# A change to a kernel

A Trainium2 kernel in raw Bass. Each change is traced through the code before it is run; then its result is given, and at the end why.

## The inputs

From the reference program:

~~~python
kernel_name = 'mk_gps_d2_gnn_r32_fb1e00'
~~~

The reference program's inputs, by name, type and shape:

~~~text
x: float32 [625, 512]
src: int32 [10000]
dst: int32 [10000]
L0_gnn_t0: float32 [1]
L0_gnn_mw1_0: float32 [512, 1024]
L0_gnn_mb1_0: float32 [1024]
L0_gnn_mlg_0: float32 [1024]
L0_gnn_mlb_0: float32 [1024]
L0_gnn_mw2_0: float32 [1024, 512]
L0_gnn_mb2_0: float32 [512]
L0_gnn_t1: float32 [1]
L0_gnn_mw1_1: float32 [512, 1024]
L0_gnn_mb1_1: float32 [1024]
L0_gnn_mlg_1: float32 [1024]
L0_gnn_mlb_1: float32 [1024]
L0_gnn_mw2_1: float32 [1024, 512]
L0_gnn_mb2_1: float32 [512]
L0_gnn_t2: float32 [1]
L0_gnn_mw1_2: float32 [512, 1024]
L0_gnn_mb1_2: float32 [1024]
L0_gnn_mlg_2: float32 [1024]
L0_gnn_mlb_2: float32 [1024]
L0_gnn_mw2_2: float32 [1024, 512]
L0_gnn_mb2_2: float32 [512]
L0_gnn_lng_1: float32 [512]
L0_gnn_lnb_1: float32 [512]
L0_gnn_lng_2: float32 [512]
L0_gnn_lnb_2: float32 [512]
L0_gnn_cw: float32 [1536, 512]
L0_gnn_cb: float32 [512]
L0_mix_qkv_w: float32 [512, 1536]
L0_mix_qkv_b: float32 [1536]
L0_mix_ln_g: float32 [512]
L0_mix_ln_b: float32 [512]
L0_mix_out_w: float32 [512, 512]
L0_mix_out_b: float32 [512]
L0_ffn_Wg: float32 [512, 8]
L0_ffn_W1: float32 [8, 512, 64]
L0_ffn_b1: float32 [8, 64]
L0_ffn_W2: float32 [8, 64, 512]
L0_ffn_b2: float32 [8, 512]
L1_gnn_W_e: float32 [8, 512, 64]
L1_gnn_W_r: float32 [8, 512, 64]
L1_gnn_a: float32 [8, 320]
L1_mix_W_qkv: float32 [1536, 512]
L1_mix_b_qkv: float32 [1536]
L1_mix_W_out: float32 [512, 512]
L1_mix_b_out: float32 [512]
L1_ffn_Wg: float32 [512, 8]
L1_ffn_bg: float32 [8]
L1_ffn_W1: float32 [8, 512, 64]
L1_ffn_b1: float32 [8, 64]
L1_ffn_W2: float32 [8, 64, 512]
L1_ffn_b2: float32 [8, 512]
L1_ffn_Ws1: float32 [512, 64]
L1_ffn_bs1: float32 [64]
L1_ffn_Ws2: float32 [64, 512]
L1_ffn_bs2: float32 [512]
~~~

## The kernel

This version passes the check below. Parts that the changes do not touch are left out, as marked.

~~~python
from contextlib import ExitStack
import concourse.bass as bass
from concourse import mybir
F32 = mybir.dt.float32
F16 = mybir.dt.float16
F32R = mybir.dt.float32r
I32 = mybir.dt.int32
U32 = mybir.dt.uint32
ALU = mybir.AluOpType
ACT = mybir.ActivationFunctionType
AX_X = mybir.AxisListType.X
RMAX = bass.bass_isa.ReduceOp.max
N, E, D = 625, 10000, 512
P = 125
NT = N // P
ET = E // P
KC = D // 128
HID = 2 * D
HC = HID // 128
H, HD = 8, 64
LAYERS = 3
ONE_HOTS = 8
TURNS = ET // 2
GATHERS = 4
SCORES = 8
HX = HD + 2
# ... lines 27 to 29 left out
HALF = 2 * ((N + 3) // 4)
# ... lines 31 to 45 left out
WIDE = 96
WP = D + WIDE
HW = 4 * WIDE
ROWS = [("mb1_0", HID), ("mb1_1", HID), ("mb1_2", HID), ("mb2_0", D), ("mb2_1", D), ("mb2_2", D),
        ("lng_1", D), ("lnb_1", D), ("lng_2", D), ("lnb_2", D), ("qkv_b", 3 * D), ("out_b", D),
        ("cb", D), ("f0_b1", D), ("v_b", D), ("b_out", D), ("f1_b", WX), ("a_abs", D),
        ("a_src", D), ("a_dst", D), ("a_dif", D), ("t", LAYERS)]
COLS = [("mlg_0", HC), ("mlb_0", HC), ("mlg_1", HC), ("mlb_1", HC), ("mlg_2", HC), ("mlb_2", HC),
        ("ln_g", KC), ("ln_b", KC), ("q_b", KC), ("k_b", KC), ("a_prd", KC), ("a_difT", KC)]
def offsets(parts):
    at, out = 0, {}
    for name, n in parts:
        out[name] = (at, n)
        at += n
# ... lines 60 to 74 stand in the diff
    jobs = [(("xnT", 0, i), "act") for i in range(NT)]
    jobs += [((name, i), "dve") for name in ("qk", "v") for i in range(NT)]
    for l in range(LAYERS):
        for j in range(KC):
            jobs += [(("den", l, j), "dve"), (("num", l, j), "dve")]
        if l == 0:
            jobs += [(("kv",), "dve")] + [(("u", l, i), "dve") for i in range(EARLY)]
            jobs += lagged(lambda i: [(("qfT", i), "act")], lambda i: [(("mo", i), "dve")],
                           lambda i: [(("moT", i), "act")], lambda i: [(("mw", i), "dve")])
        jobs += lagged(lambda i: [(("u", l, i), "dve")] if l or i >= EARLY else [],
                       lambda i: [(("gT", l, i), "act")],
                       lambda i: [(("y", l, i), "dve")])
        jobs += [(("yT", l, i), "act") for i in range(NT)]
        jobs += lagged(lambda i: [(("cw", l, i), "dve")], lambda i: [],
                       lambda i: [(("xnT", 1, i), "act")] if l + 1 == LAYERS else [])
# ... lines 90 to 98 stand in the diff
            if e in turns:
                jobs += [((name, turns.index(e)) if name != "ctx" else (name,), who)]
    for g in range(NT * H + LAG):
        if g < NT * H:
            jobs += [(("pair", g // H, g % H), "dve")]
        if g >= LAG:
            i, h = divmod(g - LAG, H)
            jobs += [(("exT", i, h), "act")]
    jobs += [(("xnT", 3, i), "act") for i in range(NT)]
    jobs += [(("f1", i), "dve") for i in range(NT)]
    jobs += lagged(lambda i: [(("f1T", i), "act")], lambda i: [(("f1o", i), "dve")])
    return jobs
# ... lines 111 to 117 left out
class PsumRing:
    SLOTS = 4
    def __init__(self, ps, filled, emptied):
        self.ps, self.filled_sem, self.emptied_sem = ps, filled, emptied
        self.psum = [ps[:, 1024 * s:1024 * (s + 1)] for s in range(self.SLOTS)]
        self.place, self.nth, count = {}, [], {"act": 0, "dve": 0}
        self.banks, self.before, last = [], [], {}
        for k, (name, who) in enumerate(psum_jobs()):
# ... lines 126 to 141 left out
    def claim(self, pe, name):
        for k in sorted(self.before[self.place[name]]):
            who, n = self.nth[k]
            pe.wait_ge(self.emptied_sem[who], n)
        return self.slot(name)
    def filled(self, last_matmul):
        last_matmul.then_inc(self.filled_sem, 1)
    def wait_filled(self, eng, name):
        eng.wait_ge(self.filled_sem, self.place[name] + 1)
        return self.slot(name)
    def emptied(self, last_read, name):
        last_read.then_inc(self.emptied_sem[self.nth[self.place[name]][0]], 1)
    def wait_emptied(self, eng, name):
        who, n = self.nth[self.place[name]]
        eng.wait_ge(self.emptied_sem[who], n)
# ... lines 157 to 159 left out
    def did(self, ins):
        ins.then_inc(self.sem, 1)
        self.n += 1
        return self.n
    def wait(self, n=None):
        self.eng.wait_ge(self.sem, self.n if n is None else n)
def build_gps(nc, a, out):
    with ExitStack() as ctx:
        with nc.sbuf_tensor("arena", [128, ARENA], F32) as arena:
            pass
        rounded = {}
        for at, end, name in ((0, 13824, None), (13824, 18944, "ex_low"), (18944, 29184, None),
                              (29184, 34304, "high_0"), (34304, 39424, "high_1"),
                              (39424, ARENA, None)):
            rounded[name] = ctx.enter_context(
                nc.sbuf_tensor(name or f"beneath_{at}", [128, end - at], F32R))
        def sb(name, shape, dt=F32):
            return ctx.enter_context(nc.sbuf_tensor(name, shape, dt))
        signals = {}
        def sig(name):
            if name not in signals:
                signals[name] = ctx.enter_context(nc.semaphore(name))
            return signals[name]
        ps = ctx.enter_context(nc.psum_tensor("ps", [128, 4096], F32))
        ring = PsumRing(ps, sig("psum_filled"), {"act": sig("scalar_emptied"),
                                                 "dve": sig("vector_emptied")})
# ... lines 186 to 199 left out
        small = sb("small", [128, 64 * 16])
        xn = sb("xn", [P, NT, D])
        xnT = sb("xnT", [128, KC, N])
        fill = sb("fill", [128, 200])
        prdx = sb("prdx", [128, 3, H])
        def view(at, *shape, parts=128):
            n = 1
            for s in shape:
                n *= s
            v = arena[0:parts, at:at + n]
            if len(shape) == 2:
                v = v.rearrange("p (a b) -> p a b", a=shape[0])
            if len(shape) == 3:
                v = v.rearrange("p (a b c) -> p a b c", a=shape[0], b=shape[1])
            return v
# ... lines 215 to 223 left out
        def row(name, parts=P, lo=0, n=None):
            at, full = ROW_AT[name]
            n = n or full
            return a["rows"][at + lo:at + lo + n].partition_broadcast(parts)
# ... lines 228 to 281 left out
        f0b2 = view(4480, D)
        f0b1r = view(12800, D, parts=P)
        fh = view(13824, NT, D, parts=P)
        fg1 = view(16384, NT, D, parts=P)
# ... lines 286 to 300 stand in the diff
        edge_iota = view(35600, 320, parts=P).bitcast(F16)[:, 0:N]
        minus_ident = view(35920, 64, parts=P).bitcast(F16)[:, 0:P]
        edge_srcf = view(36050, ET, parts=P)
        edge_dstf = view(36130, ET, parts=P)
        edge_iota32 = view(23040, N, parts=P)
        sc = view(9700, SCORES, H)
        wqkv1 = view(25700, KC, 3 * D)
        ek = view(31844, KC, N)
        kn = view(25700, NT, D, parts=P)
        qT = view(0, KC, N)
        v1 = xn[:, :, :]
        wo1 = view(5500, KC, D)
        ctxb = view(2500, KC, 128)
        oT = xnT
# ... lines 315 to 321 left out
        S = view(34300, SCORED, N, parts=P)
# ... lines 323 to 365 left out
        def _(sp):
            def load(dst, src, name):
                sp.dma_start(dst, src).then_inc(sig(name), 16)
# ... lines 369 to 383 left out
            sp.wait_ge(sig("fill_ready"), 1)
# ... lines 385 to 400 left out
            ring.wait_emptied(sp, ("v", NT - 1))
# ... lines 402 to 404 left out
            ring.wait_emptied(sp, ("mw", NT - 1))
# ... lines 406 to 408 left out
            for l in range(1, LAYERS):
                ring.wait_emptied(sp, ("u", l - 1, NT - 1))
                load(w1, w(f"mw1_{l}"), "w1_loaded")
                load(b1r, row(f"mb1_{l}"), "b1_loaded")
                if l > 1:
                    sp.wait_ge(sig("xl_ready"), NT * (l - 1))
                load(lngr, row(f"lng_{l}"), "lng_loaded")
                load(lnbr, row(f"lnb_{l}"), "lng_loaded")
                ring.wait_emptied(sp, ("y", l - 1, NT - 1))
                load(w2, w(f"mw2_{l}"), "w2_loaded")
                load(b2r, row(f"mb2_{l}"), "b2_loaded")
                ring.wait_emptied(sp, ("cw", l - 1, NT - 1))
                load(cw, w("cw")[:, KC * l:KC * (l + 1), :], "cw_loaded")
            ring.wait_emptied(sp, ("u", LAYERS - 1, NT - 1))
            load(f0w1, w("f0_w1"), "f0_loaded")
            ring.wait_emptied(sp, ("num", LAYERS - 1, KC - 1))
            load(f0b1r, row("f0_b1"), "f0_loaded")
            ring.wait_emptied(sp, ("y", LAYERS - 1, NT - 1))
            load(f0w2, w("f0_w2"), "f0_loaded")
# ... lines 428 to 435 stand in the diff
            for i in range(NT):
                sp.wait_ge(sig("hr_copied"), i + 1)
# ... lines 438 to 443 stand in the diff
                return slice(DT // QUARTERS * q, DT // QUARTERS * (q + 1))
            def first_pairs(q):
                load(pt[0][:, quarter(q)], pairs_by_src[0][0:128, quarter(q)], f"first_{q}")
            def first_stage(q):
                load(stage[:, quarter(q)], pairs_by_src[1][0:128, quarter(q)], f"first_{q}")
            ring.wait_emptied(sp, ("oT", KC - 1))
            sp.wait_ge(sig("scattered_0"), 16 * TURNS)
            first_pairs(0)
            first_pairs(1)
            sp.wait_ge(sig("scattered_1"), 16 * TURNS)
# ... lines 454 to 458 left out
            for i in range(1, NT):
                if i == 2:
                    ring.wait_emptied(sp, ("y1", NT - 1))
                if i >= 3:
                    ring.wait_emptied(sp, ("pair", i - 3, H - 1))
                rows = slice(P * i, P * i + 128)
                load(pt[i % 3], pairs_by_src[0][rows, :], f"pairs_loaded_{i % 3}")
                for b in range(2):
                    sp.wait_ge(sig("merged"), H * (i - 1) + 4 * (b + 1))
                    half = slice(DT // 2 * b, DT // 2 * (b + 1))
                    load(stage[:, half], pairs_by_src[1][rows, half], f"stage_loaded_{b}")
            sp.wait_ge(sig("merged"), NT * H)
# ... lines 471 to 474 left out
            for i in range(NT):
                ring.wait_emptied(sp, ("f1o", i))
                load(out[P * i:P * i + 112, :], x[0:112, i, :], "out_stored")
                load(out[P * i + 112:P * (i + 1), :], x[112:P, i, :], "out_stored")
            sp.wait_ge(sig("out_stored"), 32 * NT)
        @block.gpsimd
        def _(pool):
# ... lines 482 to 528 left out
            for i in range(NT):
# ... lines 530 to 534 left out
                pool.tensor_tensor(o, o, b, ALU.mult).then_inc(sig("kf_ready"), 1)
# ... lines 536 to 538 left out
                if l + 1 < LAYERS:
                    largest_exponent(l + 1)
                    leave_exm_low(l + 1)
            rsqrt_ln(2 * NT)
# ... lines 543 to 549 stand in the diff
                                   .rearrange("p (h e) -> p h e", h=H),
                                   ALU.subtract).then_inc(sig("hr_low_ready"), 1)
            pool.wait_ge(sig("table_stored"), 32 * NT)
            pool.wait_ge(sig("pairs_filled"), 16 * 2 * (NP // 128))
# ... lines 554 to 559 left out
            def scatter(g, n):
                t = 2 * g + n
                pool.wait_ge(sig("product_scored" if n else "gather_scored"), g + 1)
                if g:
                    pool.wait_ge(sig(f"scattered_{n}"), 16 * g)
                pool.indirect_dma_start(
                    out=pairs[n], out_offset=bass.IndirectOffsetOnAxis(
# ... lines 567 to 573 stand in the diff
            for g in range(TURNS):
                scatter(g, 0)
                if g + GATHERS < TURNS:
                    gather(g + GATHERS)
                scatter(g, 1)
            for g in range(NT * H + LAG + SUM_LAG + STATS_LAG):
                i, h = divmod(g, H)
                if i < NT:
# ... lines 582 to 587 left out
                    pool.tensor_tensor(Sg, Sg, counts[:, i, 0:N].bitcast(F32),
                                       ALU.mult).then_inc(sig("pair_weighted"), 1)
# ... lines 590 to 600 left out
        def _(pe):
            mm = pe.matmul
            def turn(name, src_of, widths, at_of=None):
                slot = ring.claim(pe, name)
                for k, n in enumerate(widths):
                    at = at_of(k)
                    src = src_of(k)
                    rows = src.shape[0]
                    last = pe.transpose(slot[0:n, at:at + rows], src, ident[0:rows, 0:rows])
                ring.filled(last)
            def product(slot, m, lhsT_of, rhs_of, ks, n, extra=None):
                for lo in range(0, n, 512):
                    hi = min(lo + 512, n)
                    for k in range(ks):
                        last = mm(slot[0:m, lo:hi], lhsT_of(k), rhs_of(k)[:, lo:hi],
                                  start=(k == 0), stop=(k == ks - 1))
                return last
            def halves_product(slot, m, lhsT_of, rhs_of, ks, n):
                at, cut = across_banks(n).start, n // 2
                for lo, hi in ((0, cut), (cut, n)):
                    for k in range(ks):
                        last = mm(slot[0:m, at + lo:at + hi], lhsT_of(k), rhs_of(k)[:, lo:hi],
                                  start=(k == 0), stop=(k == ks - 1))
                return last
            def nodes(t, i):
                return lambda k: t[:, k, P * i:P * (i + 1)]
# ... lines 627 to 632 left out
            for n, (lo, hi) in enumerate(CHUNKS):
# ... lines 634 to 641 left out
                with pe.Fori(lo, hi) as it:
                    for k in range(ONE_HOTS):
# ... lines 644 to 648 left out
                        for i in range(NT):
                            last = mm(ps[0:P, 512 * i:512 * i + HALF],
# ... lines 651 to 653 left out
                        last.then_inc(sig("one_hots_used"), 1)
# ... lines 655 to 657 left out
            for i in range(NT):
                ring.wait_emptied(pe, ("xnT", 0, i))
# ... lines 660 to 666 left out
            def keys_with_values():
# ... lines 668 to 670 left out
                for h in range(H):
                    at = head_at(h)
                    for i in range(NT):
                        v0 = (HD + 1) * (H * i + h)
                        last = mm(slot[:, at:at + WIDE], kf[:, i, 128 * h:128 * (h + 1)],
# ... lines 676 to 678 left out
            def mix0():
# ... lines 680 to 683 left out
                def attend(i):
# ... lines 685 to 687 left out
                    for h in range(H):
                        at = head_at(h)
                        last = mm(slot[0:P, at:at + WIDE], qfT[:, i % 2, P * h:P * (h + 1)],
# ... lines 691 to 703 left out
            for l in range(LAYERS):
# ... lines 705 to 708 left out
                for j in range(KC):
                    for n, (name, low) in enumerate((("den", ex_low), ("num", exm_low))):
                        slot = ring.claim(pe, (name, l, j))
                        for b in range(2):
                            for part in (high[l][:, n], low):
                                for i in range(NT):
                                    last = mm(slot[:, 512 * b:512 * b + HALF],
# ... lines 716 to 724 left out
                def widen(i):
                    slot = ring.claim(pe, ("u", l, i))
                    for k in range(KC):
                        if i == 0:
                            pe.wait_ge(sig("hT_ready"), KC * l + k + 1)
                        for lo in range(0, HID, 512):
                            last = mm(slot[0:P, lo:lo + 512], nodes(hT, i)(k),
# ... lines 732 to 763 left out
            for i in range(NT):
                slot = ring.claim(pe, ("f0", i))
                ring.wait_emptied(pe, ("xnT", 1, i))
                ring.filled(halves_product(slot, P, nodes(xnT, i), lambda k: f0w1[:, k, :], KC, WP))
# ... lines 768 to 771 left out
            def out_f0(i):
                slot = ring.claim(pe, ("f0o", i))
                ring.wait_emptied(pe, ("f0T", i))
                for k in range(KC):
                    mm(slot[0:P, 0:D], fT[:, i % 2, P * k:P * (k + 1)], f0w2[:, k, :],
                       start=(k == 0), stop=False)
                ring.filled(mm(slot[0:P, 0:D], twos[:, :], f0b2, start=False, stop=True))
# ... lines 779 to 787 stand in the diff
                if e:
                    pe.wait_ge(sig("hotsT_ready"), e)
                for i in range(NT):
                    last = mm(turned[0:P, 128 * i:128 * i + P],
                              edge_hots[e % 2][:, 1, P * i:P * (i + 1)],
                              minus_ident, start=True, stop=True)
                last.then_inc(sig("edge_turned"), 1)
            def edge_product(e):
# ... lines 796 to 799 left out
                for part in (hr_high, hr_low):
                    for i in range(NT):
                        last = mm(product_at[0:P, at:at + D], hotsT[e % 2][:, i, :],
# ... lines 803 to 808 stand in the diff
                    slot, 128, lambda k: wqkv1[:, k, lo + 128 * j:lo + 128 * (j + 1)],
                    lambda k: xnT[:, k, :], KC, N))
            def value(i):
                slot = ring.claim(pe, ("v1", i))
                ring.filled(product(slot, P, nodes(xnT, i), lambda k: wqkv1[:, k, 2 * D:], KC, D))
            def key_turned(j):
                pe.wait_ge(sig("ek_ready"), j + 1)
                turn(("kn", j), lambda k: ek[:, j, P * k:P * (k + 1)], [P] * NT, lambda k: 128 * k)
            def context():
                slot = ring.claim(pe, ("ctx",))
                ring.wait_emptied(pe, ("kn", KC - 1))
                ring.wait_emptied(pe, ("v1", NT - 1))
                for j in range(KC):
                    for i in range(NT):
                        last = mm(slot[:, 128 * j:128 * (j + 1)], kn[:, i, 128 * j:128 * (j + 1)],
                                  v1[:, i, 128 * j:128 * (j + 1)], start=(i == 0),
                                  stop=(i == NT - 1), skip_group_check=True)
                ring.filled(last)
            def attended(j):
                ring.wait_emptied(pe, ("ctx",))
                slot = ring.claim(pe, ("oT", j))
                ring.filled(halves_product(slot, 128, lambda k: ctxb[:, j, :],
                                           lambda k: qT[:, j, :], 1, N))
            def mix1_project(i):
                ring.wait_emptied(pe, ("oT", KC - 1))
# ... lines 834 to 842 stand in the diff
                if e + 1 < TURNS:
# ... lines 844 to 849 stand in the diff
                    key_or_query("qT", 0, QUERIES.index(e))
                if e in VALUES:
                    value(VALUES.index(e))
                if e in KEYS_TURNED:
                    key_turned(KEYS_TURNED.index(e))
                if e == CONTEXT:
                    context()
                if e in ATTENDED:
# ... lines 858 to 863 stand in the diff
            pe.wait_ge(sig("gather_scored"), TURNS)
            pe.wait_ge(sig("product_scored"), TURNS)
            ring.wait_emptied(pe, ("rT", H - 1))
            sums = ring.psum[3]
            for g in range(NT * H + LAG + TURNED_LAG):
                i, h = divmod(g, H)
                if i < NT:
                    slot = ring.claim(pe, ("pair", i, h))
                    ring.filled(halves_product(slot, P, lambda k: lhsx[:, h, P * i:P * (i + 1)],
                                               lambda k: rhsx[:, h, :], 1, N))
# ... lines 874 to 879 left out
                if 0 <= i < NT:
# ... lines 881 to 886 left out
                    for k in range(NT):
                        v0 = (HD + 1) * (H * k + h)
                        last = mm(sums[0:P, at:at + WIDE],
# ... lines 890 to 892 left out
                    last.then_inc(sig("head_summed"), 1)
# ... lines 894 to 896 left out
            for i in range(NT):
                slot = ring.claim(pe, ("f1", i))
                ring.wait_emptied(pe, ("xnT", 3, i))
# ... lines 900 to 915 left out
        def _(act):
# ... lines 917 to 954 left out
            def copy_counts(n):
# ... lines 956 to 958 left out
                act.activation(raw, ps[0:P, 0:512 * NT].rearrange("p (i n) -> p i n", i=NT)
                               [:, :, 0:HALF], ACT.Copy).then_inc(sig("raw_copied"), 1)
# ... lines 961 to 1022 left out
            def mo_turned(i):
# ... lines 1024 to 1026 left out
                for k in range(KC):
                    last = act.activation(moT[:, i % 2, P * k:P * (k + 1)],
# ... lines 1029 to 1033 left out
            for l in range(LAYERS):
                for i in range(NT):
                    slot = ring.wait_filled(act, ("gT", l, i))
                    for k in range(HC):
                        at = four_to_bank(k)
                        last = act.activation(gT[:, k, P * i:P * (i + 1)], slot[:, at:at + P],
# ... lines 1040 to 1058 left out
            for i in range(NT):
                if i >= 2:
                    ring.wait_filled(act, ("f0o", i - 2))
                slot = ring.wait_filled(act, ("f0T", i))
# ... lines 1063 to 1074 stand in the diff
                    act.wait_ge(sig("edge_product"), e - 1)
# ... lines 1076 to 1081 stand in the diff
                                            bias=col(bias, j)), (name, j))
            def k_exponential(j):
                act.wait_ge(sig("kmax_ready"), j + 1)
                act.activation(ek[:, j, :], ek[:, j, :], ACT.Exp, bias=kmax[:, j:j + 1],
                               accum_out=ksum[:, j:j + 1]).then_inc(sig("ek_ready"), 1)
            def k_natural(j):
                ring.wait_emptied(act, ("v1", NT - 1))
                slot = ring.wait_filled(act, ("kn", j))
                ring.emptied(copy(kn[:, :, 128 * j:128 * (j + 1)],
                                  slot[0:P, 0:NT * 128].rearrange("p (i c) -> p i c", i=NT)),
                             ("kn", j))
            def out_turned(j):
                slot = ring.wait_filled(act, ("oT", j))
                ring.emptied(copy(oT[:, j, :], slot[:, across_banks(N)]), ("oT", j))
            def rows_turned(h):
                if h == 0:
                    act.wait_ge(sig("rhsx_terms"), 1)
                slot = ring.wait_filled(act, ("rT", h))
                rows = slot[0:HX, 0:128 * NT].rearrange("p (i n) -> p i n", i=NT)[:, :, 0:P]
                act.activation(rhsx[:, h, :].rearrange("p (i n) -> p i n", i=NT), rows,
                               ACT.Identity, scale=not_last, bias=ident[0:HX, HX - 1:HX])
# ... lines 1103 to 1111 stand in the diff
                    kq_turned("qT", qT, "q_b", QUERIES.index(e - 1))
                if e - 3 in KEYS:
                    k_exponential(KEYS.index(e - 3))
                if e - 1 in KEYS_TURNED:
                    k_natural(KEYS_TURNED.index(e - 1))
                if e - 1 in ATTENDED:
                    out_turned(ATTENDED.index(e - 1))
                if e - 1 in ROWS_TURNED:
                    rows_turned(ROWS_TURNED.index(e - 1))
            for g in range(NT * H + LAG + SUM_LAG):
# ... lines 1122 to 1136 left out
                if 0 <= j < NT and h % 4 == 3:
# ... lines 1138 to 1141 left out
                    for n in range(4):
                        at = 512 * b + WIDE * n
                        last = act.activation(otmp[:, HD * (4 * b + n):HD * (4 * b + n + 1)],
                                              ring.psum[3][0:P, at:at + HD], ACT.Copy,
                                              scale=rden[:, 4 * b + n:4 * b + n + 1])
                    last.then_inc(sig("sums_used"), 1)
# ... lines 1148 to 1161 left out
        def _(v):
            st = Steps(v, sig("vector_step"))
            TT, TS, STT = v.tensor_tensor, v.tensor_scalar, v.scalar_tensor_tensor
# ... lines 1165 to 1203 left out
            TS(neg_dstm, dstm, -1.0, None, ALU.mult).then_inc(sig("hot_terms_ready"), 1)
            TS(neg_dstw, dstw, -1.0, None, ALU.mult).then_inc(sig("hot_terms_ready"), 1)
            def one_hots(k, t):
                TS(one_hot[:, k, 0, :], iota16, srcf[:, t], None, ALU.is_equal)\
                    .then_inc(sig("one_hots_ready"), 1)
                if k % 2 == 0:
                    TS(one_hot[:, k, 1, 0:HALF], iota16[:, 0:HALF], dstm[:, t], dstw[:, t],
                       ALU.is_equal, ALU.mult).then_inc(sig("one_hots_ready"), 1)
# ... lines 1212 to 1224 left out
            def largest_exponent(l):
                st.wait()
                v.reduce_max(zmax[0:P, :], zt, AX_X).then_inc(sig("zmax_ready"), 1)
                v.wait_ge(sig("zall_ready"), l + 1)
                TS(zneg, zall, -1.0, HEADROOM, ALU.mult, ALU.add).then_inc(sig("zneg_ready"), 1)
            def weigh(l, i):
                v.wait_ge(sig("ex_ready"), NT * l + i + 1)
                TT(exm[:, i, :], exm[:, i, :], ex[:, i, :], ALU.mult).then_inc(sig("exm_ready"), 1)
                v.wait_ge(sig("exm_ready"), NT * l + i + 1)
                TT(ex_low[:, i, :], ex[:, i, :], high[l][:, 0, i, :].bitcast(F32),
                   ALU.subtract).then_inc(sig("ex_low_ready"), 1)
            lower, higher = counts[:, :, 0:HALF], counts[:, :, HALF:]
            def unpack(n):
# ... lines 1238 to 1243 left out
                if n == 0:
                    STT(out=lower, in0=higher.bitcast(F32), scalar=-PACK, in1=raw, op0=ALU.mult,
                        op1=ALU.add).then_inc(sig("unpacked"), 1)
# ... lines 1247 to 1251 left out
                last = TT(lower, lower.bitcast(F32), raw, ALU.add)
                last.then_inc(sig("unpacked" if n + 1 < len(CHUNKS) else "counts_ready"), 1)
# ... lines 1254 to 1283 left out
            def squares(i):
                v.wait_ge(sig("squares"), i + 1)
                v.tensor_reduce(nrm2[:, 16 * i:16 * (i + 1)],
                                th[:, i, :].rearrange("p (g e) -> p g e", e=HD),
                                AX_X, ALU.add).then_inc(sig("square_sums"), 1)
# ... lines 1289 to 1301 left out
            def scaled(s, name):
                for i in range(NT):
                    TT(th[:, i, D * s:D * (s + 1)].rearrange("p (g e) -> p g e", e=HD),
                       qk[:, i, D * s:D * (s + 1)].rearrange("p (g e) -> p g e", e=HD),
                       rn[:, 16 * i + H * s:16 * i + H * (s + 1)].unsqueeze(2)
                       .to_broadcast([P, H, HD]), ALU.mult).then_inc(sig(name), 1)
# ... lines 1308 to 1310 left out
            TT(tn, nrm2, rn, ALU.mult).then_inc(sig("norms_ready"), 1)
# ... lines 1312 to 1315 left out
            def aggregate(l, j):
# ... lines 1317 to 1330 left out
                TT(xT[:, j, :], xT[:, j, :], r[:, 0:N], ALU.add).then_inc(sig("hT_ready"), 1)
# ... lines 1332 to 1336 left out
            for i in range(NT):
                v.wait_ge(sig("q_logs"), i + 1)
                TT(q2[:, i, :].rearrange("p (h e) -> p h e", h=H),
                   q2[:, i, :].rearrange("p (h e) -> p h e", h=H),
                   pw[:, i, :].unsqueeze(2).to_broadcast([P, H, HD]),
                   ALU.mult).then_inc(sig("q_powers"), 1)
# ... lines 1343 to 1345 left out
            for i in range(NT):
# ... lines 1347 to 1351 left out
                TT(o, o, b, ALU.mult).then_inc(sig("qf_ready"), 1)
# ... lines 1353 to 1386 left out
            for l in range(LAYERS):
# ... lines 1388 to 1394 left out
                for i in range(NT + 2):
# ... lines 1396 to 1410 left out
                    if j >= 0:
                        if l:
# ... lines 1413 to 1418 left out
                            STT(out=xl[:, j, :], in0=y, scalar=0.0, in1=xl[:, j, :],
                                op0=ALU.max, op1=ALU.add).then_inc(sig("xl_ready"), 1)
# ... lines 1421 to 1466 left out
            def fg_in(i):
                ring.wait_emptied(v, ("f0", i))
                for n, t in ((2, fg1), (0, fg2)):
                    STT(out=t[:, i, :], in0=fh[:, i, :], scalar=p12[:, n, i:i + 1],
                        in1=f0b1r, op0=ALU.mult, op1=ALU.add).then_inc(sig("f0_in"), 1)
            def fg_sum(i):
                v.wait_ge(sig("f0_gelu"), 2 * (i + 1))
                TT(fg1[:, i, :], fg1[:, i, :], fg2[:, i, :], ALU.add).then_inc(sig("fg_ready"), 1)
# ... lines 1475 to 1482 left out
            two_weights("f0_gap", "f0_exp", 1)
            for i in range(2, NT):
                fg_in(i)
# ... lines 1486 to 1528 stand in the diff
                st.did(v.tensor_copy(prdx[HD:HX, n, :],
                                     ident[HD:HX, HX - 1 - n:HX - n].to_broadcast([2, H])))
            TS(not_last, ident[0:HX, HX - 1:HX], -1.0, 1.0, ALU.mult, ALU.add)\
                .then_inc(sig("rhsx_terms"), 1)
            v.wait_ge(sig("edge_iota_ready"), 1)
            st.did(v.tensor_copy(edge_iota, edge_iota32))
# ... lines 1535 to 1543 stand in the diff
                    .then_inc(sig("kmax_ready"), 1)
            def values(i):
                slot = ring.wait_filled(v, ("v1", i))
                ring.emptied(TT(v1[:, i, :], slot[0:P, 0:D], v1r, ALU.add), ("v1", i))
            def context():
# ... lines 1549 to 1552 left out
                slot = ring.wait_filled(v, ("ctx",))
                for j in range(KC):
                    for g in range(2):
                        r = slice(HD * g, HD * (g + 1))
                        last = TS(ctxb[r, j, HD * g:HD * (g + 1)],
# ... lines 1558 to 1560 left out
            def mix1_out(i):
                v.wait_ge(sig("wo1_loaded"), 32)
                slot = ring.wait_filled(v, ("y1", i))
                st.did(TT(x[:, i, :], x[:, i, :], b1or, ALU.add))
                st.wait()
                ring.emptied(TT(x[:, i, :], x[:, i, :], slot[0:P, 0:D], ALU.add), ("y1", i))
            def one_hots_of_edges(e):
# ... lines 1568 to 1570 left out
                st.did(TS(edge_hots[e % 2][:, 0, :], edge_iota, edge_dstf[:, t], None,
                          ALU.is_equal))
                st.wait()
                STT(out=edge_hots[e % 2][:, 1, :], in0=edge_iota, scalar=edge_srcf[:, t],
# ... lines 1575 to 1581 stand in the diff
                if t >= SCORES:
                    v.wait_ge(sig(f"scattered_{n}"), 16 * ((t - SCORES) // 2 + 1))
                v.tensor_reduce(sc[0:P, t % SCORES, :], src.rearrange("p (h e) -> p h e", h=H),
                                AX_X, ALU.add)\
# ... lines 1586 to 1591 stand in the diff
                    one_hots_of_edges(g + 2)
                if g >= 2:
                    v.wait_ge(sig("product_scored"), g - 1)
# ... lines 1595 to 1598 left out
                TT(gd[0:P, k, :], gd[0:P, k, :], gs[0:P, k, :], ALU.subtract)\
# ... lines 1600 to 1686 left out
            def g1_of(i):
# ... lines 1688 to 1697 left out
                STT(out=h3, in0=h3, scalar=0.0, in1=comb.unsqueeze(2).to_broadcast([P, H, HD]),
                    op0=ALU.max, op1=ALU.mult).then_inc(sig("g1_ready"), 1)
# ... lines 1700 to 1758 left out
~~~

## The check

Each version is built for the chip and then run in the instruction-level simulator with its race detector on. The run must end, and the outputs must be finite and agree with the reference within bounds. A version can fail by a data race, a semaphore race, a deadlock, NaN or inf, wrong values, a read of memory that it has not written, or a refusal by the build. The simulator fills memory that was never written with NaN and refuses most reads of bytes that still belong to an earlier tile. The race detector takes semaphore waits and drains, with what follows from them, as order. Queue order serves between TensorE's matmuls and transposes, except in the row-tile case below; on another engine it does not order a compute instruction's write after an earlier compute instruction's read, whatever the distance. It also counts as data races, when nothing orders them, two engines on one PSUM bank and 32-partition quadrant, reads included; two matmuls from different row tiles of one tiling mode into one bank and quadrant; and two Pool instructions in which different Q7 cores both read or both write the same 16 partitions, the cores being counted from each operand's start partition. A wait on an engine's compute instruction covers its earlier compute instructions. Most reads of SBUF or PSUM bytes last written under another tensor's name are refused, padding included.

## Change 1, to the kernel above

~~~diff
--- before.py
+++ after.py
@@ -60,15 +60,16 @@
     return out, at
 ROW_AT, ROW_LEN = offsets(ROWS)
 COL_AT, COL_LEN = offsets(COLS)
-BESIDE_EDGES = ("kT", "qT", "v1", "kn", "ctx", "oT", "y1", "rT")
-KEYS = (1, 3, 5, 7)
-QUERIES = (9, 11, 13, 15)
-VALUES = (16, 18, 19, 21, 23)
-KEYS_TURNED = (24, 25, 26, 27)
-CONTEXT = 29
-ATTENDED = (30, 31, 32, 33)
-ROWS_TURNED = (32, 33, 34, 35, 36, 37, 38, 39)
-PROJECTED = (34, 36, 38, TURNS, TURNS + 1)
+BESIDE_EDGES = ("he", "kT", "qT", "v1", "kn", "ctx", "oT", "y1", "rT")
+HE = (-1, 0, 2, 4, 6)
+KEYS = (7, 9, 11, 13)
+QUERIES = (14, 16, 18, 19)
+VALUES = (21, 23, 24, 26, 28)
+KEYS_TURNED = (29, 30, 31, 32)
+CONTEXT = 34
+ATTENDED = (35, 36, 37, 38)
+ROWS_TURNED = (35, 36, 37, 38, 39, TURNS, TURNS + 1, TURNS + 2)
+PROJECTED = (TURNS, TURNS + 1, TURNS + 2, TURNS + 3, TURNS + 4)
 SCORED = 6
 TURNED = 3
 def psum_jobs():
@@ -90,9 +91,9 @@
     jobs += [(("f0", i), "dve") for i in range(NT)]
     jobs += lagged(lambda i: [(("f0T", i), "act")], lambda i: [(("f0o", i), "dve")],
                    lambda i: [], lambda i: [(("xnT", 2, i), "act")])
-    jobs += [(("hre", i), "dve") for i in range(NT)]
+    jobs += [(("hr", i), "act") for i in range(NT)] + [(("he", 0), "act")]
     for e in range(PROJECTED[-1] + 1):
-        for turns, name, who in ((KEYS, "kT", "act"), (QUERIES, "qT", "act"),
+        for turns, name, who in ((HE, "he", "act"), (KEYS, "kT", "act"), (QUERIES, "qT", "act"),
                                  (VALUES, "v1", "dve"), (KEYS_TURNED, "kn", "act"),
                                  ((CONTEXT,), "ctx", "dve"), (ATTENDED, "oT", "act"),
                                  (ROWS_TURNED, "rT", "act"), (PROJECTED, "y1", "dve")):
@@ -286,15 +287,17 @@
         fg2 = view(18944, NT, D, parts=P)
         fT = view(21504, 2, KC * P)
         wer = view(5000, KC, 2 * D)
-        ar = view(9096, 4, D, parts=P)
+        a_abs = view(9096, D)
+        a_ends = view(24100, 3, D)
+        folds = view(0, 3, D)
+        terms = small[:, 128:192].rearrange("p (k n h) -> p k n h", k=KC, n=2)
         hea = view(11144, NT * H * (HD + 1) + WIDE - HD - 1, parts=P)
         hrx = view(36800, NT * H * HX, parts=P).rearrange("p (i h e) -> p i h e", i=NT, h=H)
         hr_high, hr_low = low[:, 0], low[:, 1]
-        tmp = view(18944, 3, D, parts=P)
         gs = view(18944, GATHERS, D)
         gd = view(20992, GATHERS, D)
         difs = [view(23040 + D * n, D, parts=P) for n in range(2)]
-        edge_hots = [view(4220 + N * n, N, parts=P).bitcast(F16)
+        edge_hots = [view(9800 + N * n, N, parts=P).bitcast(F16)
                      .rearrange("p (s n) -> p s n", s=2) for n in range(2)]
         hotsT = [rounded["high_1"][0:P, 40 + N * n:40 + N * (n + 1)]
                  .rearrange("p (i e) -> p i e", i=NT) for n in range(2)]
@@ -428,8 +431,9 @@
             load(f0b2, a["f0_b2"], "f0_loaded")
             ring.wait_emptied(sp, ("cw", LAYERS - 1, NT - 1))
             load(wer, w("w_er"), "gat_loaded")
-            for n, name in enumerate(("a_abs", "a_src", "a_dst", "a_dif")):
-                load(ar[:, n, :], row(name), "gat_loaded")
+            load(a_abs, row("a_abs", 128), "gat_loaded")
+            for n, name in enumerate(("a_src", "a_dst", "a_dif")):
+                load(a_ends[:, n, :], row(name, 128), "gat_loaded")
             ring.wait_emptied(sp, ("f0o", NT - 1))
             load(wqkv1, w("w_qkvT"), "mix1_loaded")
             load(v1r, row("v_b"), "mix1_loaded")
@@ -438,6 +442,7 @@
                 t = table[P * i:P * (i + 1), :].rearrange("p (h e) -> p h e", h=H)
                 load(t[0:112], hrx[0:112, i, :, 0:HD], "table_stored")
                 load(t[112:P], hrx[112:P, i, :, 0:HD], "table_stored")
+            ring.wait_emptied(sp, ("he", NT - 1))
             load(wo1, w("w_outT"), "wo1_loaded")
             load(b1or, row("b_out"), "wo1_loaded")
             def quarter(q):
@@ -543,7 +548,7 @@
             pool.iota(edge_iota32, pattern=[[1, N]], base=0, channel_multiplier=0,
                       allow_small_or_imprecise_dtypes=True).then_inc(sig("edge_iota_ready"), 1)
             for i in range(NT):
-                pool.wait_ge(sig("hr_high_ready"), i + 1)
+                ring.wait_emptied(pool, ("hr", i))
                 pool.tensor_tensor(hr_low[:, i, :].rearrange("p (h e) -> p h e", h=H),
                                    hrx[:, i, :, 0:HD],
                                    hr_high[:, i, :].bitcast(F32)
@@ -567,7 +572,6 @@
                         ap=pairi[:, t:t + 1], axis=0),
                     in_=sc[:, t % SCORES, :], in_offset=None
                 ).then_inc(sig(f"scattered_{n}"), 16)
-            pool.wait_ge(sig("tmp_free"), 1)
             pool.wait_ge(sig("spare_loaded"), 32)
             for g in range(GATHERS):
                 gather(g)
@@ -779,9 +783,9 @@
             lagged(turn_f0, out_f0, lambda i: None, lambda i: turn_xn(2, [i]))
             pe.wait_ge(sig("gat_loaded"), 80)
             for i in range(NT):
-                slot = ring.claim(pe, ("hre", i))
+                slot = ring.claim(pe, ("hr", i))
                 ring.wait_emptied(pe, ("xnT", 2, i))
-                ring.filled(product(slot, P, nodes(xnT, i), lambda k: wer[:, k, :], KC, 2 * D))
+                ring.filled(product(slot, P, nodes(xnT, i), lambda k: wer[:, k, D:2 * D], KC, D))
             turned, product_at = ring.psum[2], ring.psum[3]
             def edge_turn(e):
                 pe.wait_ge(sig("edge_hots_ready"), e + 1)
@@ -803,6 +807,15 @@
                                   part[:, i, :], start=(part is hr_high and i == 0),
                                   stop=(part is hr_low and i == NT - 1))
                 last.then_inc(sig("edge_product"), 1)
+            def sources(i):
+                slot = ring.claim(pe, ("he", i))
+                for k in range(KC):
+                    mm(slot[0:P, 0:D], xnT[:, k, P * i:P * (i + 1)], wer[:, k, 0:D],
+                       start=(k == 0), stop=(k == KC - 1))
+                    last = mm(slot[0:P, D:D + 2 * H], xnT[:, k, P * i:P * (i + 1)],
+                              terms[:, k].rearrange("p n h -> p (n h)"),
+                              start=(k == 0), stop=(k == KC - 1))
+                ring.filled(last)
             def key_or_query(name, lo, j):
                 slot = ring.claim(pe, (name, j))
                 ring.filled(halves_product(
@@ -834,9 +847,10 @@
                 pe.wait_ge(sig("wo1_loaded"), 32)
                 slot = ring.claim(pe, ("y1", i))
                 ring.filled(product(slot, P, nodes(oT, i), lambda k: wo1[:, k, :], KC, D))
-            ring.wait_emptied(pe, ("hre", NT - 1))
-            pe.wait_ge(sig("hrx_ready"), NT)
+            ring.wait_emptied(pe, ("hr", NT - 1))
             edge_turn(0)
+            pe.wait_ge(sig("terms_ready"), KC)
+            sources(0)
             pe.wait_ge(sig("hr_low_ready"), NT)
             pe.wait_ge(sig("mix1_loaded"), 32)
             for e in range(PROJECTED[-1] + 1):
@@ -844,6 +858,8 @@
                     edge_turn(e + 1)
                 if e < TURNS:
                     edge_product(e)
+                if e in HE:
+                    sources(HE.index(e))
                 if e in KEYS:
                     key_or_query("kT", D, KEYS.index(e))
                 if e in QUERIES:
@@ -858,6 +874,7 @@
                     attended(ATTENDED.index(e))
                 if e in ROWS_TURNED:
                     h = ROWS_TURNED.index(e)
+                    ring.wait_emptied(pe, ("he", NT - 1))
                     turn(("rT", h), lambda k: hrx[:, k, h, :], [HX] * NT, lambda k: 128 * k)
                 if e in PROJECTED:
                     mix1_project(PROJECTED.index(e))
@@ -1063,12 +1080,11 @@
                 ring.emptied(copy(fT[:, i % 2, :], slot[:, 0:KC * P]), ("f0T", i))
             xn_turned(2)
             for i in range(NT):
-                slot = ring.wait_filled(act, ("hre", i))
+                slot = ring.wait_filled(act, ("hr", i))
                 act.activation(hrx[:, i, :, 0:HD],
-                               slot[0:P, D:2 * D].rearrange("p (h e) -> p h e", h=H), ACT.Copy)\
+                               slot[0:P, 0:D].rearrange("p (h e) -> p h e", h=H), ACT.Copy)\
                    .then_inc(sig("hr_copied"), 1)
-                act.activation(hr_high[:, i, :], slot[0:P, D:2 * D], ACT.Copy)\
-                   .then_inc(sig("hr_high_ready"), 1)
+                ring.emptied(act.activation(hr_high[:, i, :], slot[0:P, 0:D], ACT.Copy), ("hr", i))
             def edge_turned(e):
                 act.wait_ge(sig("edge_turned"), e + 1)
                 if e >= 2:
@@ -1076,6 +1092,16 @@
                 act.activation(hotsT[e % 2], ring.psum[2][0:P, 0:128 * NT]
                                .rearrange("p (i n) -> p i n", i=NT)[:, :, 0:P], ACT.Copy)\
                    .then_inc(sig("hotsT_ready"), 1)
+            hea4 = hea[:, 0:NT * H * (HD + 1)].rearrange("p (i h e) -> p i h e", i=NT, h=H)
+            def sources(i):
+                if i == 0:
+                    act.wait_ge(sig("hea_ready"), 2)
+                slot = ring.wait_filled(act, ("he", i))
+                act.activation(hea4[:, i, :, 0:HD],
+                               slot[0:P, 0:D].rearrange("p (h e) -> p h e", h=H), ACT.Copy)
+                ring.emptied(act.activation(
+                    hrx[:, i, :, HD:HX],
+                    slot[0:P, D:D + 2 * H].rearrange("p (n h) -> p h n", n=2), ACT.Copy), ("he", i))
             def kq_turned(name, dst, bias, j):
                 slot = ring.wait_filled(act, (name, j))
                 ring.emptied(act.activation(dst[:, j, :], slot[:, across_banks(N)], ACT.Identity,
@@ -1103,9 +1129,11 @@
                 ring.emptied(act.activation(lhsx[:, h, :].rearrange("p (i n) -> p i n", i=NT),
                                             rows, ACT.Identity, scale=prdx_of(0, h),
                                             bias=prdx_of(1, h)), ("rT", h))
-            for e in range(TURNS + 1):
+            for e in range(ROWS_TURNED[-1] + 2):
                 if e < TURNS:
                     edge_turned(e)
+                if e - 1 in HE:
+                    sources(HE.index(e - 1))
                 if e - 1 in KEYS:
                     kq_turned("kT", ek, "k_b", KEYS.index(e - 1))
                 if e - 1 in QUERIES:
@@ -1486,43 +1514,32 @@
                 if i > 2:
                     fg_sum(i - 1)
             fg_sum(NT - 1)
+            v.wait_ge(sig("gat_loaded"), 80)
+            def by_head(t):
+                return t.rearrange("p (h e) -> p h e", h=H)
+            def fold_destinations(k):
+                st.did(TT(folds[:, 0, :], wer[:, k, 0:D], a_ends[:, 1, :], ALU.mult))
+                st.wait()
+                v.tensor_reduce(terms[:, k, 0, :], by_head(folds[:, 0, :]), AX_X, ALU.add)\
+                    .then_inc(sig("folded"), 1)
+                v.wait_ge(sig("folded"), k + 1)
+            def fold_sources(k):
+                st.did(TT(folds[:, 1, :], wer[:, k, 0:D], a_ends[:, 0, :], ALU.mult))
+                st.did(TT(folds[:, 2, :], wer[:, k, D:2 * D], a_ends[:, 2, :], ALU.mult))
+                st.wait()
+                st.did(TT(folds[:, 1, :], folds[:, 1, :], folds[:, 2, :], ALU.subtract))
+                st.wait()
+                v.tensor_reduce(terms[:, k, 1, :], by_head(folds[:, 1, :]), AX_X, ALU.add)\
+                    .then_inc(sig("terms_ready"), 1)
+                v.wait_ge(sig("terms_ready"), k + 1)
             for i in range(NT):
                 add_to_x(("f0o", i), i)
                 ring.wait_emptied(v, ("f0o", i))
                 stats_of_x(i)
                 if i:
                     normed_x(i - 1)
+                    fold_destinations(i - 1)
             normed_x(NT - 1)
-            v.wait_ge(sig("gat_loaded"), 80)
-            flat = hea[:, 0:NT * H * (HD + 1)]
-            hea4 = flat.rearrange("p (i h e) -> p i h e", i=NT, h=H)
-            st.did(v.memset(flat.rearrange("p (g e) -> p g e", e=HD + 1)[:, :, HD:HD + 1], 1.0))
-            st.did(v.memset(hea[:, NT * H * (HD + 1):], 0.0))
-            st.did(TT(ar[:, 3, :], ar[:, 3, :], ar[:, 0, :], ALU.subtract))
-            st.wait()
-            st.did(TS(ar[:, 0, :], ar[:, 0, :], 2.0, None, ALU.mult))
-            st.wait()
-            for i in range(NT):
-                slot = ring.wait_filled(v, ("hre", i))
-                v.wait_ge(sig("hr_high_ready"), i + 1)
-                ring.emptied(v.tensor_copy(hea4[:, i, :, 0:HD],
-                                           slot[0:P, 0:D].rearrange("p (h e) -> p h e", h=H)),
-                             ("hre", i))
-                ring.wait_emptied(v, ("hre", i))
-                he_i, hr_i = hea4[:, i, :, 0:HD], hrx[:, i, :, 0:HD]
-                for n, t in ((2, he_i), (1, he_i), (3, hr_i)):
-                    st.did(TT(tmp[:, n - 1, :].rearrange("p (h e) -> p h e", h=H), t,
-                              ar[:, n, :].rearrange("p (h e) -> p h e", h=H), ALU.mult))
-                st.wait()
-                st.did(v.tensor_reduce(hrx[:, i, :, HD],
-                                       tmp[:, 1, :].rearrange("p (h e) -> p h e", h=H),
-                                       AX_X, ALU.add))
-                st.did(TT(tmp[:, 0, :], tmp[:, 0, :], tmp[:, 2, :], ALU.subtract))
-                st.wait()
-                v.tensor_reduce(hrx[:, i, :, HD + 1],
-                                tmp[:, 0, :].rearrange("p (h e) -> p h e", h=H),
-                                AX_X, ALU.add).then_inc(sig("hrx_ready"), 1)
-                v.wait_ge(sig("hrx_ready"), i + 1)
             v.wait_ge(sig("prdx_loaded"), 16 * 2 * 3)
             st.did(TT(prdx[0:HD, 1, :], prdx[0:HD, 1, :], prdx[0:HD, 2, :], ALU.subtract))
             for n in range(2):
@@ -1535,9 +1552,14 @@
             st.did(v.tensor_copy(edge_srcf, srci[0:P, :]))
             st.did(v.tensor_copy(edge_dstf, dsti[0:P, :]))
             st.did(v.memset(sc, 0.0))
+            flat = hea[:, 0:NT * H * (HD + 1)]
+            v.memset(flat.rearrange("p (g e) -> p g e", e=HD + 1)[:, :, HD:HD + 1], 1.0)\
+                .then_inc(sig("hea_ready"), 1)
+            v.memset(hea[:, NT * H * (HD + 1):], 0.0).then_inc(sig("hea_ready"), 1)
+            st.did(TT(a_ends[:, 2, :], a_ends[:, 2, :], a_abs, ALU.subtract))
+            st.did(TS(a_abs, a_abs, 2.0, None, ALU.mult))
             st.did(TS(minus_ident, ident[0:P, 0:P], -1.0, None, ALU.mult))
             st.wait()
-            v.sem_inc(sig("tmp_free"), 1)
             def k_largest(j):
                 ring.wait_emptied(v, ("kT", j))
                 v.tensor_reduce(kmax[:, j:j + 1], ek[:, j, :], AX_X, ALU.max, negate=True)\
@@ -1575,7 +1597,7 @@
                     in1=edge_hots[e % 2][:, 0, :], op0=ALU.is_equal, op1=ALU.subtract)\
                     .then_inc(sig("edge_hots_ready"), 1)
             def weighted_rise(dst, src, name):
-                STT(out=dst, in0=src, scalar=0.0, in1=ar[:, 0, :], op0=ALU.max,
+                STT(out=dst, in0=src, scalar=0.0, in1=a_abs[0:P, :], op0=ALU.max,
                     op1=ALU.mult).then_inc(sig(name), 1)
             def score(src, g, n):
                 t = 2 * g + n
@@ -1586,6 +1608,8 @@
                     .then_inc(sig("product_scored" if n else "gather_scored"), 1)
             one_hots_of_edges(0)
             one_hots_of_edges(1)
+            for k in range(KC):
+                fold_sources(k)
             for g in range(TURNS):
                 k, dif = g % GATHERS, difs[g % 2]
                 if g + 2 < TURNS:
~~~

### Trace

1. The hunks in order.
- Job tables: "he" joins `BESIDE_EDGES`. `HE = (-1, 0, 2, 4, 6)` is new, and the other turns shift later. Ring jobs "hre" (dve) become "hr" (act) and "he" (act).
- Views: `ar` and `tmp` go. `a_abs` (9096), `a_ends` (24100), `folds` (0) and `terms` (`small[:, 128:192]`) come in. `edge_hots` moves to 9800.
- SP: attention rows load on 128 partitions, and the `wo1` load waits for ("he", 4).
- Pool: `hr_low` waits on ("hr", i), and the `tmp_free` wait goes.
- PE: the hr product is D wide. `sources(i)` is new, with waits on `terms_ready` and ("he", 4).
- Act: hr is emptied here, and `sources` copies he and the two extra columns. The loop is longer.
- DVE: folds of the weights, the old hre loop removed, memsets signal `hea_ready`, and `a_ends[2]` and `a_abs` are prepared before the edges. `a_abs` is read in `weighted_rise`, and `fold_sources` runs after two one-hots.

2. Job order. Is "he" claimed in the order in which jobs are listed? The list has hr 0..4, then he 0, then at e=0 he 1, e=2 he 2, e=4 he 3, e=6 he 4. PE issues `sources(0)` before the loop, then `HE.index(0)=1` at e=0, and so on. At e=7, key 0 comes. ACT runs `HE.index(e-1)`: e=0 gives index 0, e=1 gives 1, e=7 gives 4, and kT 0 falls at e=8. At e=40, rT 5 precedes y1 0 in both lists. The last rT is at turn 42, which ACT takes at e=43, the last trip of `range(44)`. The counts close. The DVE call sites of `mix1_out` are left out and not judged.

3. Start of the edges. Can the new waits form a cycle? PE issues `edge_turn(0)` after `edge_hots_ready` 1, then waits `terms_ready` 4. DVE issues one-hots 0 and 1, then four `fold_sources`, none of whose printed waits depends on PE beyond loads and earlier DVE work. ACT waits `edge_turned` 1, then `hea_ready` 2, which two DVE memsets gave before the one-hots. Pool's new wait, before `hr_low`, is only for ("hr", i). No cycle appears in these lines.

4. Arena ranges in words. `folds` takes 0..1536 and `f0b2` begins at 4480. `a_abs` 9096..9608 ends before `sc` 9700..9764. The one-hots take 9800..11050 and `hea` begins at 11144. `a_ends` takes 24100..25636, between `difs` (ends 24064) and `wqkv1` (25700). The printed views are disjoint while live. The earlier owners of 24100..25636 and of `small[:, 128:192]` are in lines left out, so nothing is concluded there.

5. `gat_loaded`. One load of `wer`, one of `a_abs` and three of `a_ends` give 5*16 = 80, which DVE and PE wait for. The Trainium skill's DMA page says the data of a DMA has landed only at its full increment, and 80 is the full sum. DVE now waits before `fold_destinations(0)`, the first reader.

6. The fold arithmetic. The old column HD was he times a_dst. Now `a_ends[:, 1, :]` is a_dst and `terms[:, k, 0, :]` sums it over each head. The old column HD+1 was he·a_src − hr·(a_dif − a_abs). The new one is `wer[:, k, 0:D]`·`a_ends[0]` minus `wer[:, k, D:2*D]`·`a_ends[2]`, with `a_ends[2]` already reduced by `a_abs`. Since he = xn·W, the result is equal up to rounding. `fold_destinations` runs for i-1 = 0..3, that is KC trips. All 64 words of `terms` are written on 128 partitions before `terms_ready` reaches 4.

7. Reuse of `folds`. Does trip k+1 overwrite `folds` while trip k is read? `v.wait_ge(sig("folded"), k + 1)` follows the reduce. In `fold_sources`, `terms_ready` k+1 is waited for after the reduce. The in-place subtract comes after `st.wait()`, and a second `st.wait()` stands before the reduce. This closes. ACT writes `qT` at 0.. from e=15, after he 0 was filled, which PE issued after `terms_ready` 4.

8. PSUM of "he". The main product writes columns 0..511, one bank. The side product writes 512..527, the next bank, so interleaved `start` flags act on separate zero regions. Per the Trainium skill's PSUM page, a first matmul clears bits only in its own 2 KiB bank, so the groups do not disturb each other. ACT reads both after `wait_filled`. Operands are SBUF in and PSUM out, with K=128, M=125, N=512 and 16. Legal.

9. `wo1` (5500..7548) overlays `wer`. The load waits for ("he", 4) emptied, which follows every PE read of `wer`. The DVE fold reads are covered through `terms_ready`, which PE waited for before he 0.

10. The DVE preparation block. The new lines are
`st.did(TT(a_ends[:, 2, :], a_ends[:, 2, :], a_abs, ALU.subtract))`
`st.did(TS(a_abs, a_abs, 2.0, None, ALU.mult))`.
The first reads words 9096..9608 as its second input. The second writes the same 512 words on the same 128 partitions. What stands between them? `st.did` only attaches an increment (`ins.then_inc(self.sem, 1)`) and counts. The wait is `st.wait()`, and the next one comes after `minus_ident`, behind both. The removed block had `st.wait()` between the subtract from `ar[:, 3, :]` and the doubling of `ar[:, 0, :]`, and that wait has gone.

11. Can anything else order that pair? Both sit on VectorE. No semaphore wait, drain or other instruction separates them. The check states that on an engine other than TensorE queue order does not order a write after an earlier read, whatever the distance. The Trainium skill's VectorE page describes a pipeline flush after each op, but warns that it is a start-to-start gap and no data-visibility fence, so it cannot stand in for the wait. The pair is a write after read on overlapping bytes with no order: a race on every schedule. On silicon the values might well come out right, but the detector reports it.

12. Neighbours. The two `hea` memsets write disjoint words, column HD of each group and the tail. The `hea` writes of ACT touch columns 0..HD-1 after `hea_ready` 2. `minus_ident` touches 35920.. and does not meet `a_abs`. `TS` reads and writes `a_abs` within one instruction, element for element. The later readers, `fold_sources` and `weighted_rise`, come after `st.wait()`. Only the pair of step 10 is open.

13. Pool. Dropping `tmp_free` lets gathers into 18944.. start sooner. `tmp` no longer exists, but `fg2` (18944..21504) is read by the DVE `fg_sum`, and `fT` by PE. Pool waits for ("hr", i), which ACT empties after PE has filled hr, which PE issues after the f0 stage and ("xnT", 2, i). That stage consumed `fg1` after `fg_ready`, whose increments follow the reads of `fg2`. This closes.

14. Weighing. The job order, waits, layout and arithmetic close in what is printed. The unordered read and doubling of `a_abs` is certain on every schedule and occurs before the first edge turn, before any final result. The forecast is a data race, on VectorE, between the subtract that reads `a_abs` and the multiply that overwrites it.

Verdict before the run: it fails with a data race (chance of passing: 4 in 100).

### Result

The version passed the check. It also gave the right result on a Trainium2 chip.

## Why change 1 passed

A near version failed with a data race:

~~~text
RaceCondition: Single-core race (core 0)
WRITE(arena) without proper synchronization with prior op WRITE(arena) that updates f0_loaded to 16, but this WRITE only waited on f0_loaded >= 0. Both are SDMA packets (numbered per (queue, engine) ring, over the whole run, in the order their producers registered them): prior is packets on HWDGE queue of SP (qSPDynamicHW) engines 0,1,2,3,4,5,6,7,8,9,10,11,12,13,14,15 (#48 on engine 0); current is packets on HWDGE queue of SP (qSPDynamicHW) engines 0,1,2,3,4,5,6,7,8,9,10,11,12,13,14,15 (#57 on engine 0): same ring (engine 0), but no packet from #48 up to (not including) #57 carries DMB or WB,  [cut]
[cut]
~~~

From that version to this one (the hunks that bear on the fault; 3 others are left out):

~~~diff
--- before.py
+++ after.py
@@ -288,8 +288,7 @@
         fT = view(21504, 2, KC * P)
         wer = view(5000, KC, 2 * D)
-        a_abs = view(9096, D, parts=P)
+        a_abs = view(9096, D)
         a_ends = view(24100, 3, D)
-        folds = view(0, 4, D)
-        a_abs_wide = folds[:, 3, :]
+        folds = view(0, 3, D)
         terms = small[:, 128:192].rearrange("p (k n h) -> p k n h", k=KC, n=2)
         hea = view(11144, NT * H * (HD + 1) + WIDE - HD - 1, parts=P)
@@ -433,8 +432,7 @@
             ring.wait_emptied(sp, ("cw", LAYERS - 1, NT - 1))
             load(wer, w("w_er"), "gat_loaded")
-            load(a_abs, row("a_abs"), "gat_loaded")
+            load(a_abs, row("a_abs", 128), "gat_loaded")
             for n, name in enumerate(("a_src", "a_dst", "a_dif")):
                 load(a_ends[:, n, :], row(name, 128), "gat_loaded")
-            load(a_abs_wide, row("a_abs", 128), "gat_loaded")
             ring.wait_emptied(sp, ("f0o", NT - 1))
             load(wqkv1, w("w_qkvT"), "mix1_loaded")
@@ -1559,5 +1557,5 @@
                 .then_inc(sig("hea_ready"), 1)
             v.memset(hea[:, NT * H * (HD + 1):], 0.0).then_inc(sig("hea_ready"), 1)
-            st.did(TT(a_ends[:, 2, :], a_ends[:, 2, :], a_abs_wide, ALU.subtract))
+            st.did(TT(a_ends[:, 2, :], a_ends[:, 2, :], a_abs, ALU.subtract))
             st.did(TS(a_abs, a_abs, 2.0, None, ALU.mult))
             st.did(TS(minus_ident, ident[0:P, 0:P], -1.0, None, ALU.mult))
~~~

The exposed place is the load area for the fold constants. SP queues these loads after `ring.wait_emptied(sp, ("cw", LAYERS - 1, NT - 1))`, which comes before the f0 work and says nothing about `f0_loaded`. The near version also issued `load(a_abs_wide, row("a_abs", 128), "gat_loaded")` into `folds[:, 3, :]`, words 1536 to 2047.

The message reports a DMA write over an earlier DMA write that set `f0_loaded` to 16, with a wait only on 0. That is likely `load(f0w1, ...)`, the first f0 load. Counting one number per load, #48 plus nine (`f0b1r`, `f0w2`, `f0b2`, `wer`, `a_abs`, three `a_ends`, `a_abs_wide`) gives #57. The Trainium skill's DMA page gives the rule: a shared queue does not order two DMAs; the full completion semaphore does.

Here no DMA fills `folds`. `load(a_abs, row("a_abs", 128), "gat_loaded")` serves all 128 partitions at 9096, and VectorE alone writes the `folds` scratch, words 0 to 1535, in the fold phase. It does so after `ring.wait_emptied(v, ("f0", i))` for every i, hence after PE's f0 products and, likely, its unprinted wait for the weights. An overwrite of weights still in use on a chip was not run.

That the detector accepts the `a_abs` read followed by its doubling is shown by the run; no printed line explains it.

The trace in hindsight. Steps 11 and 14 went wrong; the facts of step 10 stand. Steps 11 and 14 called the pair `TT(a_ends[:, 2, :], a_ends[:, 2, :], a_abs, ...)` and `TS(a_abs, a_abs, 2.0, ...)` a race "on every schedule". The passing version has exactly this pair, and it was neither reported nor wrong on the chip. The stated check says queue order does not order a write after an earlier read there, yet the run reported nothing for this pair. Step 11 also used the VectorE page's stale-data warning, measured for read-after-write, against a write-after-read, while the same page says the next op does not start until the pipe empties, though it adds that an op that is not held starts earlier. Certainty was unfounded.

No step asked who held words 0 to 1535 before `folds`. Step 7 looked only at reuse inside the folds and at the later `qT`. The SP block and `fg_in`, both printed, show which side waits for the f0 stage and which does not.

To carry over. When a scratch view is laid over an earlier load's buffer, check for each writer, DMA or engine, that it waits for that load and for its last reader. A later place on the same DMA queue does not order a write after an earlier write.
